# A change to a kernel

A Trainium2 kernel in raw Bass. Each change is traced through the code before it is run; then its result is given, and at the end why.

## The inputs

From the reference program:

~~~python
kernel_name = 'mk_seq_preln_d1_jaxref_r4_5a07e1'
~~~

The reference program's inputs, by name, type and shape:

~~~text
L0_attn_x: float32 [8, 1024, 256]
L0_attn_W_q: float32 [256, 256]
L0_attn_W_k: float32 [256, 256]
L0_attn_W_v: float32 [256, 256]
L0_attn_W_o: float32 [256, 256]
L0_attn_log_c: float32 []
L0_attn_beta: float32 []
L0_attn_attention_bias: float32 []
L0_ffn_kernel: bfloat16 [256, 256]
L0_ffn_input_scale: float32 [1]
L0_ffn_kernel_scale: float32 [1]
L0_ffn_bias: bfloat16 [256]
~~~

## The kernel

This version passes the check below. Parts that the changes do not touch are left out, as marked.

~~~python
from contextlib import ExitStack
import concourse.bass as bass
from concourse import mybir
ALU = mybir.AluOpType
ACT = mybir.ActivationFunctionType
AX = mybir.AxisListType
F32 = mybir.dt.float32
# ... lines 8 to 13 stand in the diff
THETA_MAX = 14.4
EXPONENT_MAX = 60.0
B, S, D = 8, 1024, 256
H, DH = 16, 16
HG, HPG = 4, 4
GT = 4
GTOK = GT * P
NG = B * S // GTOK
NJ = B * HG
KT = S // P
QH = S // GTOK
# ... lines 25 to 31 stand in the diff
    pass
class Steps:
    def __init__(self, eng, sem, start):
        self.eng, self.sem, self.start, self.n = eng, sem, start, 0
    def __call__(self, ins):
        ins.then_inc(self.sem, 1)
        self.n += 1
        self.eng.wait_ge(self.sem, self.start + self.n)
    def mark(self, ins):
        ins.then_inc(self.sem, 1)
        self.n += 1
    def settle(self):
        self.eng.wait_ge(self.sem, self.start + self.n)
# ... lines 45 to 49 left out
def hold(eng, passed):
    eng.sem_inc(passed, 1)
def _sb(nc, ctx, name, shape, dt=F32):
    return ctx.enter_context(nc.sbuf_tensor(name, shape, dt))
def _sem(nc, ctx, name):
    return ctx.enter_context(nc.semaphore(name))
def emit_setup(nc, g):
    with ExitStack() as ctx:
        def sb(name, shape, dt=F32):
            return _sb(nc, ctx, name, shape, dt)
# ... lines 60 to 69 left out
        v_steps, a_steps, to_act, to_dve, g_steps = (
            _sem(nc, ctx, n) for n in ("v_steps", "a_steps", "to_act", "to_dve", "g_steps"))
        with nc.Block() as block:
            @block.sync
            def _(sp):
                for k, a in enumerate((g.log_c, g.beta, g.attention_bias, g.input_scale, g.kernel_scale)):
                    sp.dma_start(srow[0:1, k:k + 1], a.rearrange("(a n) -> a n", a=1)).then_inc(s_in, 16)
                sp.dma_start(brow[:, :], g.ffn_bias.rearrange("(a n) -> a n", a=1)).then_inc(s_in, 16)
                for k, w in enumerate((g.W_q, g.W_k, g.W_v, g.W_o)):
                    sp.dma_start(wraw[:, k], w.rearrange("(c p) d -> p c d", p=P)).then_inc(w_in, 16)
                sp.dma_start(kraw[:, :, :], g.ffn_w.rearrange("(c p) d -> p c d", p=P)).then_inc(k_in, 16)
            @block.gpsimd
            def _(pool):
                step = Steps(pool, g_steps, 0)
                step.mark(pool.memset(g.ident[:, :], 0.0))
                step.mark(pool.memset(g.ident_b[:, :], 0.0))
                step.mark(pool.memset(g.sel[:, :], 0.0))
                pool.memset(ones_r[:, :], 1.0).then_inc(consts, 1)
                pool.memset(ones_rb[:, :], 1.0).then_inc(consts, 1)
                step.settle()
# ... lines 90 to 99 stand in the diff
            @block.tensor
            def _(pe):
                pe.wait_ge(consts, 5)
                pe.wait_ge(s_in, 16 * 6)
                pe.matmul(g.ps[:, 0, 0:5], ones_r[:, :], srow[:, 0:5], start=True, stop=True).then_inc(sc_ps, 1)
                pe.matmul(g.ps[:, 1, 0:D], ones_rb[:, :], brow[:, :], start=True, stop=True).then_inc(sc_ps, 1)
                pe.wait_ge(w_in, 16 * 4)
                for k in range(4):
                    for oc in range(2):
                        for dc in range(2):
                            ins = pe.transpose(g.ps[:, 2 + k, dc * D + oc * P:dc * D + oc * P + P],
                                               wraw[:, k, oc, dc * P:(dc + 1) * P], g.ident[:, :])
                    ins.then_inc(wt_ps, 1)
            @block.scalar
            def _(act):
# ... lines 115 to 120 stand in the diff
                do(2, t[:, 12:13], g.C_SP, ACT.Ln)
                act.wait_ge(to_dve, 3)
                act.activation(t[:, 13:14], t[:, 12:13], ACT.Exp, scale=0.5).then_inc(to_dve, 1)
                do(3, t[:, 16:17], t[:, 15:16], ACT.Ln, bias=1.0)
                act.activation(t[:, 17:18], t[:, 15:16], ACT.Ln, scale=-1.0, bias=1.0).then_inc(to_dve, 1)
                act.activation(g.EAB, t[:, 18:19], ACT.Exp).then_inc(to_dve, 1)
                for k in range(4):
                    act.wait_ge(wt_ps, k + 1)
                    dst = g.wT[:, :, k * D:(k + 1) * D] if k < 3 else g.woT[:, :, :]
# ... lines 130 to 132 left out
            def _(v):
# ... lines 134 to 166 left out
                step(v.memset(g.run_max[:, :], -3.0e38))
def emit_project(nc, g):
# ... lines 169 to 175 stand in the diff
        veps, lnv, rstd, rtmp = (sb(n, [P, GT]) for n in ("veps", "lnv", "rstd", "rtmp"))
        xnT = sb("xnT", [P, 2, GTOK])
        qkv = sb("qkv", [P, GT, 3 * H, DH])
        sq = sb("sq", [P, GT, 3 * H, DH])
        ss, lnss, y, y2 = (sb(n, [P, GT, 3 * H]) for n in ("ss", "lnss", "y", "y2"))
        nrm, e, rp, tn, tt, f, a, kf = (sb(n, [P, GT, 2 * H]) for n in ("nrm", "e", "rp", "tn", "tt", "f", "a", "kf"))
# ... lines 182 to 196 stand in the diff
                sp.dma_start(xt[:, 0], g.x_g[0]).then_inc(x_in[0], 16)
                def group(i, u, last=False):
                    j = 2 * i + u
                    if not last:
                        sp.wait_ge(xn_rdy, j + 1)
# ... lines 202 to 225 stand in the diff
                pe.sem_inc(t_ps, 1)
                def group(i, u):
# ... lines 228 to 243 left out
                        ins.then_inc(qkv_ps, 1)
                    pe.wait_ge(rows_rdy, j + 1)
# ... lines 246 to 266 stand in the diff
                    act.wait_ge(var_rdy, j + 1)
                    step(act.activation(lnv[:, :], veps[:, :], ACT.Ln))
                    act.activation(rstd[:, :], lnv[:, :], ACT.Exp, scale=-0.5).then_inc(rs0_rdy, 1)
                    for dc in range(2):
                        act.wait_ge(xT_ps, 2 * j + dc + 2)
                        act.activation(xnT[:, dc, :], g.ps[:, dc, :], ACT.Copy).then_inc(xT_rdy, 1)
                    for t in range(GT):
                        act.wait_ge(qkv_ps, 4 * j + t + 1)
                        src = g.ps[:, 2 + 2 * (t % 2):4 + 2 * (t % 2), 0:384]
                        act.activation(sq[:, t].rearrange("p (a h) d -> p a (h d)", a=2), src,
                                       ACT.Square).then_inc(qkv_free, 1)
                        act.activation(qkv[:, t].rearrange("p (a h) d -> p a (h d)", a=2), src,
                                       ACT.Copy).then_inc(qkv_free, 1)
                    act.wait_ge(ss_rdy, j + 1)
                    step(act.activation(lnss[:, :, :], ss[:, :, :], ACT.Ln))
                    act.activation(y[:, :, :], lnss[:, :, :], ACT.Exp, scale=-0.5).then_inc(y0_rdy, 1)
                    act.wait_ge(n_rdy, j + 1)
                    act.activation(e[:, :, :], nrm[:, :, :], ACT.Exp, scale=g.M2SC).then_inc(e_rdy, 1)
# ... lines 285 to 292 stand in the diff
            @block.vector
# ... lines 294 to 299 stand in the diff
                for hg in range(HG):
                    v.tensor_scalar(v_rows[:, hg, :, :, DH:DH + 1], qk_rows[:, 0, :, 0:HPG, 17:18], g.EAB, None,
                                    ALU.add).then_inc(d_steps, 1)
# ... lines 303 to 309 stand in the diff
                    step.settle()
                    hold(v, passed_v)
# ... lines 312 to 314 left out
                    v.tensor_scalar(veps[:, :], mv[:, :, 1], EPS, None, ALU.add).then_inc(var_rdy, 1)
# ... lines 316 to 358 left out
                    rq, rk = qk_rows[:, 0], qk_rows[:, 1]
                    v.wait_ge(t_ps, 8 * j + 1)
                    v.tensor_tensor(rq[:, :, :, 0:DH], qkv[:, :, 0:H, :],
                                    f[:, :, 0:H].unsqueeze(3).broadcast_to([P, GT, H, DH]), ALU.mult)
                    v.tensor_tensor(rk[:, :, :, 0:DH], qkv[:, :, H:2 * H, :],
                                    kf[:, :, H:].unsqueeze(3).broadcast_to([P, GT, H, DH]), ALU.mult)
# ... lines 365 to 377 stand in the diff
def emit_attend(nc, g):
# ... lines 379 to 404 stand in the diff
            body(0, first=True)
            with eng.Fori(1, NB - 1) as i:
                body(i)
            body(NB - 1, last=True)
# ... lines 409 to 420 stand in the diff
                    sp.dma_start(g.o_d[bass.ds(j, 1), qh * GTOK:(qh + 1) * GTOK, :].rearrange(
                        "a (t p) f -> p (a t) f", p=P), Os[:, qh].rearrange("p t h w -> p t (h w)")).then_inc(o_out[qh], 16)
                def body(i, first=False, last=False):
                    for u in range(2):
                        j = 2 * i + u
# ... lines 426 to 470 stand in the diff
                    n = SLOTS * i + q
                    pe.wait_ge(exp_done, n + 5)
                    if kt == 0:
                        pe.wait_ge(ot_free, (SLOTS // KT) * i + q // KT + 1)
# ... lines 475 to 477 left out
                    ins.then_inc(pv_done, 1)
                def to_token_rows(x, qh):
                    pe.wait_ge(ot_free, x + 3)
                    pe.wait_ge(os_rdy, x + 1)
# ... lines 482 to 502 stand in the diff
                        if s < SLOTS:
                            if k == 13:
# ... lines 505 to 524 stand in the diff
                    act.wait_ge(pv_done, n + 1)
                    act.activation(W[:, q % 2], U[:, q % 4], ACT.Exp, scale=g.NEGB).then_inc(exp_done, 1)
                def body(i, first=False, last=False):
                    for s in range(SLOTS + (1 if last else 0)):
                        if s < SLOTS:
# ... lines 530 to 536 stand in the diff
                v.sem_inc(ttr_done, 2)
# ... lines 538 to 594 stand in the diff
                v.tensor_scalar(red[:, 0:1], g.run_max[:, :], -U_EXACT, None, ALU.is_gt).then_inc(max_steps, 1)
                v.tensor_scalar(red[:, 1:2], g.NEGB, -EXPONENT_MAX / THETA_MAX, None, ALU.is_lt).then_inc(max_steps, 1)
                v.wait_ge(max_steps, 2 * NB + 2)
                v.tensor_tensor(red[:, 0:1], red[:, 0:1], red[:, 1:2], ALU.add).then_inc(max_steps, 1)
                v.wait_ge(bc_rdy, 2 * HPG * NJ + 1)
                v.tensor_copy(g.flag[:, :], g.ps[0:1, 7, 0:1]).then_inc(max_steps, 1)
def emit_general(nc, g):
# ... lines 602 to 617 stand in the diff
                with eng.Fori(0, NJ) as j:
                    with eng.Fori(0, HPG) as h:
                        with eng.Fori(0, KT) as t:
                            body(j, h, t, (j * HPG + h) * KT + t)
                if stored is not None:
                    eng.wait_ge(stored, 16 * (NJ * HPG * KT + 1))
        with nc.Block() as block:
            @block.sync
# ... lines 626 to 640 stand in the diff
                steps(sp, body, gout)
# ... lines 642 to 688 stand in the diff
                    v.tensor_tensor(T[:, :], X[:, :], Z[:, :], ALU.add).then_inc(v_rdy, 1)
                    v.wait_ge(a_rdy, 3 * n + 2)
                    step(v.tensor_reduce(low[:, :], X[:, :], AX.X, ALU.min))
                    step(v.tensor_scalar(shift[:, :], low[:, :], g.NEGB, -1.0, ALU.mult, ALU.mult))
                    v.sem_inc(v_rdy, 1)
                    v.wait_ge(p_rdy, 3 * n + 2)
                    v.tensor_copy(WT[:, :, :].rearrange("p k q -> p (k q)"),
                                  g.ps[:, 5:7, :].rearrange("p a k -> p (a k)")).then_inc(v_rdy, 1)
# ... lines 697 to 699 left out
def emit_finish(nc, g):
    with ExitStack() as ctx:
        def sb(name, shape, dt=F32):
            return _sb(nc, ctx, name, shape, dt)
# ... lines 704 to 725 left out
        passed_v, passed_sp = (_sem(nc, ctx, "fi_passed_" + n) for n in ("v", "sp"))
        with nc.Block() as block:
            @block.sync
            def _(sp):
                def load(i, j, u):
                    sp.dma_start(xt[:, u], g.x_g[bass.ds(j, 1)].rearrange("a p t d -> (a p) t d")).then_inc(in2[u], 16)
                    for hg in range(HG):
                        sp.dma_start(o_in[:, u, hg].rearrange("p t h w -> p t (h w)"),
                                     g.o_d[bass.ds(4 * i + hg, 1), u * GTOK:(u + 1) * GTOK, :].rearrange(
                                         "a (t p) f -> p (a t) f", p=P)).then_inc(in2[u], 16)
                def group(i, u, last=False):
                    j = 2 * i + u
                    if not last:
                        sp.wait_ge(res_rdy, j + 1)
                        hold(sp, passed_sp)
                        load(i + u, j + 1, 1 - u)
                    sp.wait_ge(res_rdy, j + 2)
                    hold(sp, passed_sp)
                    sp.dma_start(g.out_g[bass.ds(j, 1)].rearrange("a p t d -> (a p) t d"), res[:, u]).then_inc(res_out[u], 16)
# ... lines 745 to 753 left out
            def _(pe):
                pe.sem_inc(xqT_ps, 1)
                def group(i, u):
# ... lines 757 to 781 left out
                with pe.Fori(0, NG // 2) as i:
                    group(i, 0)
# ... lines 784 to 789 stand in the diff
                    act.wait_ge(on_rdy, j + 1)
                    act.activation(sq[:, :, :, :], on[:, :, :, :], ACT.Square).then_inc(osq_rdy, 1)
                    act.wait_ge(oss_rdy, j + 1)
                    step(act.activation(lnss[:, :, :], ss[:, :, :], ACT.Ln))
                    act.activation(y[:, :, :], lnss[:, :, :], ACT.Exp, scale=-0.5).then_inc(oy_rdy, 1)
# ... lines 795 to 803 left out
                    act.activation(yb[:, :, :].rearrange("p (a t) d -> p a (t d)", a=2), g.ps[:, 6:8, :], ACT.Identity,
                                   scale=g.S_OUT).then_inc(yb_rdy, 1)
# ... lines 806 to 809 left out
            def _(v):
# ... lines 811 to 813 left out
                def group(i, u):
# ... lines 815 to 876 left out
def layer_kernel(nc, x, W_q, W_k, W_v, W_o, log_c, beta, attention_bias, ffn_w, input_scale, kernel_scale,
# ... lines 878 to 880 left out
    g.W_q, g.W_k, g.W_v, g.W_o, g.log_c, g.beta, g.attention_bias = W_q, W_k, W_v, W_o, log_c, beta, attention_bias
# ... lines 882 to 889 stand in the diff
        def sb(name, shape, dt=F32):
# ... lines 891 to 897 stand in the diff
        g.bias_b = sb("bias_b", [P, D], BF16)
        g.flag = sb("flag", [1, 1], I32)
        g.run_max = sb("run_max", [P, 1])
        g.ps = root.enter_context(nc.psum_tensor("ps", [P, 8, 512], F32))
# ... lines 902 to 923 left out
    shape = inputs["L0_attn_x"].shape
# ... lines 925 to 928 left out
~~~

## The check

Each version is built for the chip and then run in the instruction-level simulator with its race detector on. The run must end, and the outputs must be finite and agree with the reference within bounds. A version can fail by a data race, a semaphore race, a deadlock, NaN or inf, wrong values, a read of memory that it has not written, or a refusal by the build. The simulator fills memory that was never written with NaN and refuses most reads of bytes that still belong to an earlier tile.

## Change 1, to the kernel above

~~~diff
--- before.py
+++ after.py
@@ -8,6 +8,7 @@
 BF16 = mybir.dt.bfloat16
 I32 = mybir.dt.int32
 P = 128
+ACT_SET = "natural_log_exp_and_others"
 EPS = 1e-5
 U_EXACT = 1100.0
 A_FLOOR = 1e-8
@@ -25,7 +26,9 @@
 VW = DH + 2
 OW = DH + 1
 RU = 19
-RD = 18
+Q_PARTS = (0, 0, 0, 1, 1, 2)
+K_PARTS = (0, 1, 2, 0, 1, 0)
+RS = RU * len(Q_PARTS)
 QPJ = QH * KT
 FLT_MAX = 3.4028234e38
 class Shared:
@@ -90,10 +93,11 @@
                 for m in (g.ident, g.ident_b):
                     pool.affine_select(out=m[:, :], in_=m[:, :], compare_op=ALU.not_equal, fill=1.0, base=0,
                                        pattern=[[-1, P]], channel_multiplier=1).then_inc(consts, 1)
-                for a in range(HPG):
+                for part in range(3):
                     ins = pool.affine_select(out=g.sel[:, :], in_=g.sel[:, :], compare_op=ALU.not_equal, fill=1.0,
-                                             base=-(32 * a + RU - 1), pattern=[[0, P]], channel_multiplier=1)
-                    if a < HPG - 1:
+                                             base=-(RU * Q_PARTS.index(part) + RU - 1), pattern=[[0, P]],
+                                             channel_multiplier=1)
+                    if part < 2:
                         step(ins)
                     else:
                         ins.then_inc(consts, 1)
@@ -115,6 +119,7 @@
                 def do(n, *a, **k):
                     act.wait_ge(to_act, n)
                     act.activation(*a, **k).then_inc(to_dve, 1)
+                act.preload_act_table_set(ACT_SET)
                 do(1, t[:, 8:10], t[:, 6:8], ACT.Exp)
                 act.wait_ge(to_dve, 1)
                 act.activation(t[:, 10:12], t[:, 8:10], ACT.Ln, bias=1.0).then_inc(to_dve, 1)
@@ -169,7 +174,7 @@
     with ExitStack() as ctx:
         def sb(name, shape, dt=F32):
             return _sb(nc, ctx, name, shape, dt)
-        STEPS_PROJECT = 37
+        STEPS_PROJECT = 38
         xt = sb("xt", [P, 2, GT, D])
         xn = sb("xn", [P, GT, D])
         stats, mv = sb("stats", [P, GT, 6]), sb("mv", [P, GT, 2])
@@ -182,15 +187,21 @@
         vg = sb("vg", [P, GT, H])
         qk_rows = sb("qk_rows", [P, 2, GT, H, 32])
         v_rows = sb("v_rows", [P, HG, GT, HPG, VW])
-        qk_T = sb("qk_T", [P, 2, HG, GTOK])
+        parts = sb("parts", [P, 3, 2, HG, GTOK], BF16)
+        rest = sb("rest", [P, 2, HG, GTOK])
+        amax = sb("amax", [P, 3, 2 * H])
+        amax_r, prod = sb("amax_r", [2 * H, 1]), sb("prod", [1, 3 * H])
+        opens = sb("opens", [1, HG], I32)
         (var_rdy, rs0_rdy, xn_rdy, xT_ps, xT_rdy, qkv_ps, qkv_free, sq_rdy, ss_rdy, y0_rdy,
-         n_rdy, e_rdy, rows_rdy, t_ps, t_free, v_out, T_out, d_steps, a1, vrow_rdy) = (
+         n_rdy, e_rdy, rows_rdy, t_ps, v_out, T_out, d_steps, a1, vrow_rdy) = (
             _sem(nc, ctx, n) for n in (
                 "var_rdy", "rs0_rdy", "xn_rdy", "xT_ps", "xT_rdy", "qkv_ps", "qkv_free",
-                "sq_rdy", "ss_rdy", "y0_rdy", "n_rdy", "e_rdy", "rows_rdy", "t_ps", "t_free",
+                "sq_rdy", "ss_rdy", "y0_rdy", "n_rdy", "e_rdy", "rows_rdy", "t_ps",
                 "v_out", "T_out", "pd_steps", "pa_steps", "vrow_rdy"))
+        (hi_rdy, rest_rdy, mid_rdy, low_rdy, amax_rdy, am_ps, open_rdy, open_out) = (
+            _sem(nc, ctx, "pr_" + n) for n in ("hi", "rest", "mid", "low", "amax", "am_ps", "open", "open_out"))
         x_in = [_sem(nc, ctx, f"x_in{u}") for u in range(2)]
-        passed_v, passed_sp = (_sem(nc, ctx, "pr_passed_" + n) for n in ("v", "sp"))
+        passed_v, passed_sp, passed_pe = (_sem(nc, ctx, "pr_passed_" + n) for n in ("v", "sp", "pe"))
         with nc.Block() as block:
             @block.sync
             def _(sp):
@@ -202,24 +213,43 @@
                         hold(sp, passed_sp)
                         sp.dma_start(xt[:, 1 - u],
                                      g.x_g[bass.ds(j + 1, 1)].rearrange("a p t d -> (a p) t d")).then_inc(x_in[1 - u], 16)
-                    sp.wait_ge(t_free, 8 * (j + 1) + 2)
+                    sp.wait_ge(low_rdy, 8 * (j + 1) + 1)
                     hold(sp, passed_sp)
                     for n, dst in ((0, g.qT_d), (1, g.kT_d)):
-                        sp.dma_start(dst[bass.ds(i, 1), :, :, u * GTOK:(u + 1) * GTOK].rearrange(
-                            "b g p t -> p (b g) t"), qk_T[:, n]).then_inc(T_out, 16)
+                        for part in range(3):
+                            sp.dma_start(dst[bass.ds(4 * i, HG), part, :, u * GTOK:(u + 1) * GTOK].rearrange(
+                                "g p t -> p g t"), parts[:, part, n]).then_inc(T_out, 16)
                     sp.wait_ge(vrow_rdy, j + 1)
                     hold(sp, passed_sp)
                     for hg in range(HG):
                         sp.dma_start(g.v_d[bass.ds(4 * i + hg, 1), u * GTOK:(u + 1) * GTOK, :].rearrange(
                             "b (t p) f -> p (b t) f", p=P),
                             v_rows[:, hg].rearrange("p t h w -> p t (h w)")).then_inc(v_out, 16)
+                    if u == 1:
+                        sp.wait_ge(open_rdy, i + 1)
+                        hold(sp, passed_sp)
+                        sp.dma_start(g.open_d[bass.ds(i, 1), :], opens[:, :]).then_inc(open_out, 16)
                 with sp.Fori(0, NG // 2 - 1) as i:
                     group(i, 0)
                     group(i, 1)
                 group(NG // 2 - 1, 0)
                 group(NG // 2 - 1, 1, last=True)
-                sp.wait_ge(T_out, 32 * (NG + 1))
+                sp.wait_ge(T_out, 96 * (NG + 1))
+                sp.wait_ge(open_out, 16 * (B + 1))
                 sp.wait_ge(v_out, 64 * (NG + 1))
+            @block.gpsimd
+            def _(pool):
+                pool.sem_inc(low_rdy, 1)
+                def group(i, u):
+                    j = 2 * i + u
+                    for m in range(8):
+                        if m % 4 == 0:
+                            pool.wait_ge(mid_rdy, 2 * j + m // 4 + 1)
+                        pool.tensor_tensor(parts[:, 2, m // 4, m % 4, :], rest[:, m // 4, m % 4, :],
+                                           parts[:, 1, m // 4, m % 4, :], ALU.subtract).then_inc(low_rdy, 1)
+                with pool.Fori(0, NG // 2) as i:
+                    group(i, 0)
+                    group(i, 1)
             @block.tensor
             def _(pe):
                 pe.sem_inc(xT_ps, 1)
@@ -246,21 +276,27 @@
                     for n in range(2):
                         for hg in range(HG):
                             m = 4 * n + hg
-                            pe.wait_ge(t_free, 8 * j + m + 1)
+                            pe.wait_ge(rest_rdy, 8 * j + m + 1)
                             for t in range(GT):
                                 ins = pe.transpose(
                                     g.ps[:, 6 + m % 2, t * P:(t + 1) * P],
                                     qk_rows[:, n, t, hg * HPG:(hg + 1) * HPG, :].rearrange("p h r -> p (h r)"),
                                     g.ident[:, :])
                             ins.then_inc(t_ps, 1)
+                    if u == 1:
+                        pe.wait_ge(amax_rdy, 2 * i + 1)
+                        pe.transpose(g.ps[0:2 * H, 0, 0:P], amax[:, 2, :], g.ident[:, :]).then_inc(am_ps, 1)
+                        pe.wait_ge(amax_rdy, 2 * i + 2)
+                        hold(pe, passed_pe)
+                        pe.transpose(g.ps[0:1, 1, 0:2 * H], amax_r[:, :], g.ident[0:2 * H, 0:2 * H]).then_inc(am_ps, 1)
                 with pe.Fori(0, NG // 2) as i:
                     group(i, 0)
                     group(i, 1)
             @block.scalar
             def _(act):
+                act.preload_act_table_set(ACT_SET)
                 act.sem_inc(qkv_free, 4)
-                act.sem_inc(t_free, 2)
-                act.sem_inc(T_out, 32)
+                act.sem_inc(T_out, 96)
                 def group(i, u):
                     j = 2 * i + u
                     step = Steps(act, a1, 2 * j)
@@ -285,8 +321,11 @@
                     for m in range(8):
                         act.wait_ge(t_ps, 8 * j + m + 2)
                         if m == 0:
-                            act.wait_ge(T_out, 32 * (j + 1))
-                        act.activation(qk_T[:, m // 4, m % 4, :], g.ps[:, 6 + m % 2, :], ACT.Copy).then_inc(t_free, 1)
+                            act.wait_ge(T_out, 96 * (j + 1))
+                        act.activation(parts[:, 0, m // 4, m % 4, :], g.ps[:, 6 + m % 2, :], ACT.Copy).then_inc(hi_rdy, 1)
+                    for n in range(2):
+                        act.wait_ge(rest_rdy, 8 * j + 4 * n + 6)
+                        act.activation(parts[:, 1, n], rest[:, n], ACT.Copy).then_inc(mid_rdy, 1)
                 with act.Fori(0, NG // 2) as i:
                     group(i, 0)
                     group(i, 1)
@@ -294,6 +333,8 @@
             def _(v):
                 v.sem_inc(xn_rdy, 1)
                 v.sem_inc(v_out, 64)
+                v.sem_inc(rest_rdy, 2)
+                v.sem_inc(open_out, 16)
                 v.memset(qk_rows[:, :, :, :, :], 0.0).then_inc(d_steps, 1)
                 v.wait_ge(d_steps, 1)
                 v.memset(qk_rows[:, 0, :, :, 16:17], 1.0).then_inc(d_steps, 1)
@@ -303,7 +344,7 @@
                 v.wait_ge(d_steps, 2 + HG)
                 def group(i, u):
                     j = 2 * i + u
-                    step = Steps(v, d_steps, 2 + HG + j * STEPS_PROJECT)
+                    step = Steps(v, d_steps, 2 + HG + i * (2 * STEPS_PROJECT + 3) + u * STEPS_PROJECT)
                     v.wait_ge(x_in[u], 16 * (i + 1))
                     for t in range(GT):
                         step.mark(v.bn_stats(stats[:, t, :], xt[:, u, t, :]))
@@ -365,13 +406,30 @@
                     v.tensor_copy(rq[:, :, :, 17], tt[:, :, 0:H])
                     v.tensor_copy(rq[:, :, :, 18], rp[:, :, 0:H])
                     v.scalar_tensor_tensor(rk[:, :, :, 16], tt[:, :, H:], -1.0, rp[:, :, H:], ALU.mult, ALU.mult)
-                    v.tensor_scalar(rk[:, :, :, 17], rp[:, :, H:], -1.0, None, ALU.mult)
-                    v.tensor_scalar(rk[:, :, :, 18], a[:, :, H:], 1.0 / EPS, None, ALU.mult).then_inc(rows_rdy, 1)
+                    v.tensor_scalar(rk[:, :, :, 17], rp[:, :, H:], -1.0, None, ALU.mult).then_inc(rows_rdy, 1)
                     for hg in range(HG):
                         ins = v.tensor_scalar(v_rows[:, hg, :, :, DH + 1], a[:, :, H + hg * HPG:H + (hg + 1) * HPG],
                                               1.0 / EPS, None, ALU.mult)
                     ins.then_inc(vrow_rdy, 1)
-                    assert step.n == STEPS_PROJECT, step.n
+                    for m in range(8):
+                        v.wait_ge(hi_rdy, 8 * j + m + 1)
+                        if m == 0:
+                            v.wait_ge(low_rdy, 8 * j + 1)
+                        v.tensor_tensor(rest[:, m // 4, m % 4, :], g.ps[:, 6 + m % 2, :], parts[:, 0, m // 4, m % 4, :],
+                                        ALU.subtract).then_inc(rest_rdy, 1)
+                    step(v.tensor_reduce(amax[:, u, :], a[:, :, :].rearrange("p t h -> p h t"), AX.X, ALU.max))
+                    if u == 1:
+                        v.tensor_tensor(amax[:, 2, :], amax[:, 0, :], amax[:, 1, :], ALU.max).then_inc(amax_rdy, 1)
+                        v.wait_ge(am_ps, 2 * i + 1)
+                        v.tensor_reduce(amax_r[:, :], g.ps[0:2 * H, 0, 0:P], AX.X, ALU.max).then_inc(amax_rdy, 1)
+                        v.wait_ge(am_ps, 2 * i + 2)
+                        step(v.tensor_copy(prod[:, 0:2 * H], g.ps[0:1, 1, 0:2 * H]))
+                        step(v.tensor_tensor(prod[:, 2 * H:], prod[:, 0:H], prod[:, H:2 * H], ALU.mult))
+                        step(v.tensor_reduce(prod[:, 0:HG], prod[:, 2 * H:].rearrange("p (g h) -> p g h", g=HG), AX.X,
+                                             ALU.max))
+                        v.wait_ge(open_out, 16 * (i + 1))
+                        v.tensor_scalar(opens[:, :], prod[:, 0:HG], EPS, None, ALU.is_gt).then_inc(open_rdy, 1)
+                    assert step.n == STEPS_PROJECT + 3 * u, step.n
                 with v.Fori(0, NG // 2) as i:
                     group(i, 0)
                     group(i, 1)
@@ -379,26 +437,28 @@
     with ExitStack() as ctx:
         def sb(name, shape, dt=F32):
             return _sb(nc, ctx, name, shape, dt)
-        qT, kT = sb("qT", [P, 2, S]), sb("kT", [P, 2, S])
+        qS = sb("qS", [P, 2, HPG, S], BF16)
+        kS = sb("kS", [P, 2, HPG, S], BF16)
         vt = sb("vt", [P, 2, KT, HPG, VW])
-        rqb = sb("rqb", [P, 2, HPG, S])
-        M = sb("M", [P, 2, HPG, GTOK])
+        opens = sb("opens_all", [1, NJ], I32)
+        rqb = sb("rqb", [P, HPG, S])
+        M = sb("M", [P, HPG, GTOK])
         U = sb("U", [P, 4, HPG, GTOK])
         W = sb("W", [P, 2, HPG, GTOK])
         OTs = sb("OTs", [P, 2, GTOK])
         Os = sb("Os", [P, 2, GT, HPG, OW])
         cm = sb("cm", [P, 4 * QPJ])
-        red = sb("red", [P, 2])
-        two, sel_ones = sb("two", [P, 1]), sb("sel_ones", [P, 1])
-        names = ("m_rdy", "d_rdy", "ttr_done", "ln_done", "exp_done", "pv_done", "bc_rdy", "rqb_rdy",
-                 "ot_free", "tb_rdy", "os_rdy", "max_steps", "zeroed")
-        (m_rdy, d_rdy, ttr_done, ln_done, exp_done, pv_done, bc_rdy, rqb_rdy, ot_free, tb_rdy, os_rdy,
-         max_steps, zeroed) = (_sem(nc, ctx, "at_" + n) for n in names)
-        passed_pool, passed_v, passed_sp = (_sem(nc, ctx, "at_passed_" + n) for n in ("pool", "v", "sp"))
+        red, ones_c = sb("red", [P, 2]), sb("ones_c", [P, 1])
+        names = ("d_rdy", "ttr_done", "ln_done", "exp_done", "pv_done", "bc_rdy", "rqb_rdy", "m_rdy",
+                 "ot_free", "tb_rdy", "os_rdy", "max_steps", "zeroed", "opens_in")
+        (d_rdy, ttr_done, ln_done, exp_done, pv_done, bc_rdy, rqb_rdy, m_rdy, ot_free, tb_rdy, os_rdy,
+         max_steps, zeroed, opens_in) = (_sem(nc, ctx, "at_" + n) for n in names)
+        passed_v, passed_sp = (_sem(nc, ctx, "at_passed_" + n) for n in ("v", "sp"))
         in_rdy = [_sem(nc, ctx, f"at_in{u}") for u in range(2)]
         o_out = [_sem(nc, ctx, f"at_o_out{h}") for h in range(2)]
         NB = NJ // 2
         SLOTS = 2 * QPJ
+        IN_UNIT = 16 * (2 * len(Q_PARTS) + 1)
         def split(q):
             return (q // QPJ) % 2, (q % QPJ) // KT, q % KT
         def run(body, eng):
@@ -409,12 +469,14 @@
         with nc.Block() as block:
             @block.sync
             def _(sp):
-                def load(j, u, ij):
-                    src = (g.qT_d.rearrange("b g p s -> (b g) p s"), g.kT_d.rearrange("b g p s -> (b g) p s"))
-                    for buf, d in ((qT, src[0]), (kT, src[1])):
-                        sp.dma_start(buf[:, u, :], d[bass.ds(ij, 1)].rearrange("a p s -> (a p) s")).then_inc(in_rdy[u], 16)
+                def load(j, u):
+                    for buf, d, order in ((qS, g.qT_d, Q_PARTS), (kS, g.kT_d, K_PARTS)):
+                        rows = d.rearrange("j c (h r) s -> j c r h s", h=HPG)
+                        for n, part in enumerate(order):
+                            sp.dma_start(buf[n * RU:(n + 1) * RU, u], rows[bass.ds(j, 1), part, 0:RU].rearrange(
+                                "a r h s -> (a r) h s")).then_inc(in_rdy[u], 16)
                     sp.dma_start(vt[:, u].rearrange("p k h w -> p k (h w)"),
-                                 g.v_d[bass.ds(ij, 1)].rearrange("a (k p) f -> p (a k) f", p=P)).then_inc(in_rdy[u], 16)
+                                 g.v_d[bass.ds(j, 1)].rearrange("a (k p) f -> p (a k) f", p=P)).then_inc(in_rdy[u], 16)
                 def store(j, qh):
                     sp.wait_ge(os_rdy, 2 * j + qh + 2)
                     hold(sp, passed_sp)
@@ -426,45 +488,29 @@
                         if not (last and u == 1):
                             sp.wait_ge(pv_done, QPJ * j + 2)
                             hold(sp, passed_sp)
-                            sp.wait_ge(m_rdy, 2 * QPJ * j)
+                            sp.wait_ge(ttr_done, 2 * QPJ * j + 2)
                             hold(sp, passed_sp)
-                            load(j + 1, 1 - u, j + 1)
+                            load(j + 1, 1 - u)
                         if not (first and u == 0):
                             store(j - 1, 1)
                         store(j, 0)
-                load(0, 0, 0)
+                sp.dma_start(opens[:, :], g.open_d.rearrange("(a b) g -> a (b g)", a=1)).then_inc(opens_in, 16)
+                load(0, 0)
                 run(body, sp)
                 store(NJ - 1, 1)
                 for qh in range(QH):
                     sp.wait_ge(o_out[qh], 16 * NJ)
-            @block.gpsimd
-            def _(pool):
-                def body(i, first=False, last=False):
-                    for s in range(SLOTS):
-                        u, qh, kt = split(s)
-                        j, n = 2 * i + u, SLOTS * i + s
-                        if s % QPJ == 0:
-                            pool.wait_ge(in_rdy[u], 48 * (i + 1))
-                            pool.wait_ge(rqb_rdy, 2 * HPG * (j + 1) + 1)
-                        pool.wait_ge(ttr_done, 2 * n)
-                        hold(pool, passed_pool)
-                        for h in range(HPG):
-                            ins = pool.tensor_scalar(M[:, s % 2, h, :], rqb[:, u, h, qh * GTOK:(qh + 1) * GTOK],
-                                                     vt[:, u, kt, h, DH + 1:DH + 2], 0.0, ALU.min, ALU.max)
-                            if h % 2:
-                                ins.then_inc(m_rdy, 1)
-                run(body, pool)
             @block.tensor
             def _(pe):
                 pe.sem_inc(pv_done, 2)
+                pe.wait_ge(opens_in, 16)
                 def distances(i, s):
                     u, qh, kt = split(s)
                     for pair in range(2):
                         pe.wait_ge(ttr_done, 2 * (SLOTS * i + s) + pair + 1)
                         for h in (2 * pair, 2 * pair + 1):
-                            r = slice(32 * h, 32 * h + RD)
-                            ins = pe.matmul(g.ps[:, h, :], kT[r, u, kt * P:(kt + 1) * P],
-                                            qT[r, u, qh * GTOK:(qh + 1) * GTOK], start=True, stop=True)
+                            ins = pe.matmul(g.ps[:, h, :], kS[0:RS, u, h, kt * P:(kt + 1) * P],
+                                            qS[0:RS, u, h, qh * GTOK:(qh + 1) * GTOK], start=True, stop=True)
                         ins.then_inc(d_rdy, 1)
                 def values(i, q):
                     u, qh, kt = split(q)
@@ -482,21 +528,23 @@
                     for t in range(GT):
                         ins = pe.transpose(g.ps[:, 6, t * P:(t + 1) * P], OTs[:, qh, t * P:(t + 1) * P], g.ident[:, :])
                     ins.then_inc(tb_rdy, 1)
-                def spread_rq(i, u, c):
+                def spread_rq(i, u):
                     j = 2 * i + u
-                    h, qh = c // 2, c % 2
-                    if c == 0:
-                        pe.wait_ge(in_rdy[u], 48 * (i + 1))
-                    pe.wait_ge(rqb_rdy, 2 * HPG * j + c + 1)
-                    r = slice(32 * h, 32 * h + RU)
-                    pe.matmul(g.ps[:, 7, :], g.sel[r, :], qT[r, u, qh * GTOK:(qh + 1) * GTOK],
-                              start=True, stop=True).then_inc(bc_rdy, 1)
+                    is_open = pe.value_load(opens[0:1, bass.ds(j, 1)], min_val=0, max_val=1)
+                    with pe.If(is_open > 0):
+                        for c in range(2 * HPG):
+                            pe.wait_ge(rqb_rdy, 2 * HPG * j + c + 1)
+                            pe.matmul(g.ps[:, 7, :], g.sel[0:RS, :], qS[0:RS, u, c // 2, (c % 2) * GTOK:(c % 2 + 1) * GTOK],
+                                      start=True, stop=True).then_inc(bc_rdy, 1)
+                    with pe.Else():
+                        pe.sem_inc(bc_rdy, 2 * HPG)
                 def body(i, first=False, last=False):
                     for s in range(SLOTS + (3 if last else 0)):
                         k, u = s % QPJ, (s // QPJ) % 2
                         if s < SLOTS:
                             if k == 0:
-                                pe.wait_ge(in_rdy[u], 48 * (i + 1))
+                                pe.wait_ge(in_rdy[u], IN_UNIT * (i + 1))
+                                spread_rq(i, u)
                             distances(i, s)
                         if s >= 3 or not first:
                             values(i, s - 3)
@@ -505,20 +553,17 @@
                                 to_token_rows(4 * i + 2 * u, 0)
                             if k == 5 and (s >= QPJ or not first):
                                 to_token_rows(4 * i + 2 * u - 1, 1)
-                            if 6 <= k < 14 and not (last and u == 1):
-                                spread_rq(i + u, 1 - u, k - 6)
-                for c in range(2 * HPG):
-                    spread_rq(0, 0, c)
                 run(body, pe)
                 to_token_rows(2 * NJ - 1, 1)
                 pe.wait_ge(max_steps, 2 * NB + 3)
-                pe.matmul(g.ps[0:1, 7, 0:1], red[:, 0:1], sel_ones[:, :], start=True, stop=True).then_inc(bc_rdy, 1)
+                pe.matmul(g.ps[0:1, 7, 0:1], red[:, 0:1], ones_c[:, :], start=True, stop=True).then_inc(bc_rdy, 1)
             @block.scalar
             def _(act):
+                act.preload_act_table_set(ACT_SET)
                 act.sem_inc(exp_done, 4)
                 def log(i, s):
                     act.wait_ge(ttr_done, 2 * (SLOTS * i + s) + 4)
-                    act.activation(U[:, s % 4], U[:, s % 4], ACT.Ln, scale=-4.0, bias=two[:, :]).then_inc(ln_done, 1)
+                    act.activation(U[:, s % 4], U[:, s % 4], ACT.Ln, scale=-2.0, bias=1.0).then_inc(ln_done, 1)
                 def power(i, q):
                     n = SLOTS * i + q
                     act.wait_ge(ln_done, n + 1)
@@ -530,7 +575,6 @@
                             log(i, s)
                         if s >= 1 or not first:
                             power(i, s - 1)
-                act.wait_ge(zeroed, 2)
                 run(body, act)
             @block.vector
             def _(v):
@@ -538,57 +582,73 @@
                 v.sem_inc(ot_free, 2)
                 v.sem_inc(rqb_rdy, 1)
                 v.sem_inc(os_rdy, 1)
-                v.memset(two[:, :], 2.0).then_inc(zeroed, 1)
-                v.memset(sel_ones[:, :], 1.0)
+                v.memset(ones_c[:, :], 1.0)
                 v.memset(g.ps[:, 4:6, :], 0.0).then_inc(zeroed, 1)
-                v.wait_ge(zeroed, 2)
-                def clamp(i, s):
+                v.wait_ge(zeroed, 1)
+                v.wait_ge(opens_in, 16)
+                def clamp(i, s, is_open):
+                    u, qh, kt = split(s)
                     n = SLOTS * i + s
                     v.wait_ge(exp_done, n + 1)
+                    v.wait_ge(in_rdy[u], IN_UNIT * (i + 1))
+                    if is_open:
+                        v.wait_ge(ttr_done, 2 * n + 2)
+                        hold(v, passed_v)
+                        for h in range(HPG):
+                            ins = v.tensor_scalar(M[:, h, :], rqb[:, h, qh * GTOK:(qh + 1) * GTOK],
+                                                  vt[:, u, kt, h, DH + 1:DH + 2], None, ALU.min)
+                        ins.then_inc(m_rdy, 1)
+                    else:
+                        v.sem_inc(m_rdy, 1)
                     for pair in range(2):
                         v.wait_ge(d_rdy, 2 * n + pair + 1)
-                        v.wait_ge(m_rdy, 2 * n + pair + 1)
+                        v.wait_ge(m_rdy, n + 1)
                         hold(v, passed_v)
                         hs = slice(2 * pair, 2 * pair + 2)
-                        v.tensor_tensor_reduce(U[:, s % 4, hs, :], M[:, s % 2, hs, :], g.ps[:, hs, :], 1.0, -3.0e38,
+                        factor = M[:, hs, :] if is_open else \
+                            vt[:, u, kt, hs, DH + 1:DH + 2].broadcast_to([P, 2, GTOK])
+                        v.tensor_tensor_reduce(U[:, s % 4, hs, :], factor, g.ps[:, hs, :], 1.0, -3.0e38,
                                                ALU.mult, ALU.max, cm[:, 2 * s + pair:2 * s + pair + 1]).then_inc(ttr_done, 1)
-                def copy_rq(j, u, c):
-                    v.wait_ge(bc_rdy, 2 * HPG * j + c + 1)
-                    if c == 0:
-                        v.wait_ge(m_rdy, 2 * QPJ * (j - 1)) if not isinstance(j, int) or j > 0 else None
-                    h, qh = c // 2, c % 2
-                    v.tensor_copy(rqb[:, u, h, qh * GTOK:(qh + 1) * GTOK], g.ps[:, 7, :]).then_inc(rqb_rdy, 1)
+                def copy_rq(j):
+                    for c in range(2 * HPG):
+                        v.wait_ge(bc_rdy, 2 * HPG * j + c + 1)
+                        v.tensor_copy(rqb[:, c // 2, (c % 2) * GTOK:(c % 2 + 1) * GTOK], g.ps[:, 7, :]).then_inc(rqb_rdy, 1)
+                    v.wait_ge(rqb_rdy, 2 * HPG * (j + 1) + 1)
                 def copy_sums(x, qh):
                     v.wait_ge(pv_done, KT * x + KT + 2)
                     v.tensor_copy(OTs[:, qh, :], g.ps[:, 4 + qh, :]).then_inc(ot_free, 1)
                 def copy_rows(j, qh):
-                    x = 2 * j + qh
-                    v.wait_ge(tb_rdy, x + 1)
+                    v.wait_ge(tb_rdy, 2 * j + qh + 1)
                     v.wait_ge(o_out[qh], 16 * j)
                     v.tensor_copy(Os[:, qh], g.ps[:, 6, :].rearrange("p (t h r) -> p t h r", t=GT, h=HPG)[:, :, :, 0:OW])\
                      .then_inc(os_rdy, 1)
-                def body(i, first=False, last=False):
-                    for s in range(SLOTS):
-                        k, u = s % QPJ, s // QPJ
-                        clamp(i, s)
+                def unit(i, u, is_open, first):
+                    for k in range(QPJ):
+                        clamp(i, QPJ * u + k, is_open)
                         if k == 12:
                             copy_sums(4 * i + 2 * u, 0)
                         if k == 15:
                             copy_rows(2 * i + u, 0)
-                        if s >= QPJ or not first:
+                        if u == 1 or not first:
                             if k == 4:
                                 copy_sums(4 * i + 2 * u - 1, 1)
                             if k == 7:
                                 copy_rows(2 * i + u - 1, 1)
-                        if 7 <= k < 15 and not (last and u == 1):
-                            copy_rq(2 * i + u + 1, 1 - u, k - 7)
+                def body(i, first=False, last=False):
+                    for u in range(2):
+                        j = 2 * i + u
+                        is_open = v.value_load(opens[0:1, bass.ds(j, 1)], min_val=0, max_val=1)
+                        with v.If(is_open > 0):
+                            copy_rq(j)
+                            unit(i, u, True, first)
+                        with v.Else():
+                            v.sem_inc(rqb_rdy, 2 * HPG)
+                            unit(i, u, False, first)
                     v.wait_ge(ttr_done, 2 * SLOTS * (i + 1) + 2)
                     v.tensor_reduce(red[:, 0:1], cm[:, :], AX.X, ALU.max).then_inc(max_steps, 1)
                     v.wait_ge(max_steps, 2 * i + 1)
                     v.tensor_tensor(g.run_max[:, :], g.run_max[:, :], red[:, 0:1], ALU.max).then_inc(max_steps, 1)
                     v.wait_ge(max_steps, 2 * i + 2)
-                for c in range(2 * HPG):
-                    copy_rq(0, 0, c)
                 run(body, v)
                 copy_sums(2 * NJ - 1, 1)
                 copy_rows(NJ - 1, 1)
@@ -602,16 +662,17 @@
     with ExitStack() as ctx:
         def sb(name, shape, dt=F32):
             return _sb(nc, ctx, name, shape, dt)
-        Qs, Ks = sb("Qs", [RU, P]), sb("Ks", [RU, S])
+        Qs, Ks = sb("Qs", [P, P], BF16), sb("Ks", [P, S], BF16)
         Vs = sb("Vs", [P, KT, VW])
+        ones_s, diag = sb("ones_s", [P, P]), sb("diag", [P, KT, P])
         rqc, low, shift = sb("rqc", [P, 1]), sb("low", [P, 1]), sb("shift", [P, 1])
         X, Z, T = sb("X", [P, S]), sb("Z", [P, S]), sb("T", [P, S])
         WT = sb("WT", [P, KT, P])
         Og = sb("Og", [P, OW])
         gin, p_rdy, v_rdy, a_rdy, gout = (_sem(nc, ctx, "ge_" + n) for n in ("in", "p_rdy", "v_rdy", "a_rdy", "out"))
-        run_known = _sem(nc, ctx, "ge_flag_read")
-        gv, ga = _sem(nc, ctx, "ge_v_steps"), _sem(nc, ctx, "ge_a_steps")
-        qrows, krows = (d.rearrange("b g (h r) s -> (b g h) r s", h=HPG) for d in (g.qT_d, g.kT_d))
+        passed_sp = _sem(nc, ctx, "ge_passed_sp")
+        gv, ga, ga_ones = (_sem(nc, ctx, "ge_" + n) for n in ("v_steps", "a_steps", "ones"))
+        GIN = 16 * (2 * len(Q_PARTS) + 1)
         def steps(eng, body, stored=None):
             needed = eng.value_load(g.flag[0:1, 0:1], min_val=0, max_val=2 * P)
             with eng.If(needed > 0):
@@ -626,15 +687,19 @@
             def _(sp):
                 def body(j, h, t, n):
                     sp.wait_ge(gout, 16 * (n + 1))
-                    hold(sp, run_known)
-                    sp.dma_start(Qs[:, :], qrows[bass.ds(j * HPG + h, 1), 0:RU, bass.ds(t * P, P)].rearrange(
-                        "a r s -> (a r) s")).then_inc(gin, 16)
-                    sp.dma_start(Ks[:, :], krows[bass.ds(j * HPG + h, 1), 0:RU, :].rearrange(
-                        "a r s -> (a r) s")).then_inc(gin, 16)
+                    hold(sp, passed_sp)
+                    for c, part in enumerate(Q_PARTS):
+                        sp.dma_start(Qs[c * RU:(c + 1) * RU, :], g.qT_d[bass.ds(j, 1), part, bass.ds(h * 32, RU),
+                                                                     bass.ds(t * P, P)].rearrange(
+                            "a r s -> (a r) s")).then_inc(gin, 16)
+                    for c, part in enumerate(K_PARTS):
+                        sp.dma_start(Ks[c * RU:(c + 1) * RU, :], g.kT_d[bass.ds(j, 1), part, bass.ds(h * 32, RU),
+                                                                     :].rearrange(
+                            "a r s -> (a r) s")).then_inc(gin, 16)
                     sp.dma_start(Vs[:, :, :], g.v_d[bass.ds(j, 1), :, bass.ds(h * VW, VW)].rearrange(
                         "a (k p) w -> p (a k) w", p=P)).then_inc(gin, 16)
-                    sp.wait_ge(v_rdy, 7 * n + 7)
-                    hold(sp, run_known)
+                    sp.wait_ge(v_rdy, 8 * n + 8)
+                    hold(sp, passed_sp)
                     sp.dma_start(g.o_d[bass.ds(j, 1), bass.ds(t * P, P), bass.ds(h * OW, OW)].rearrange(
                         "a p w -> (a p) w"), Og[:, :]).then_inc(gout, 16)
                 sp.sem_inc(gout, 16)
@@ -642,47 +707,57 @@
             @block.tensor
             def _(pe):
                 def body(j, h, t, n):
-                    pe.wait_ge(gin, 48 * (n + 1))
+                    pe.wait_ge(gin, GIN * (n + 1))
+                    pe.wait_ge(v_rdy, 8 * n + 1)
                     for half in range(2):
                         ks = slice(half * 512, (half + 1) * 512)
-                        pe.matmul(g.ps[:, half, :], Qs[0:RD, :], Ks[0:RD, ks], start=True, stop=True)
-                        pe.matmul(g.ps[:, 2 + half, :], g.sel[0:RU, :], Ks[:, ks], start=True, stop=True)
-                    pe.matmul(g.ps[:, 4, 0:1], Qs[:, :], g.sel[0:RU, 0:1], start=True, stop=True).then_inc(p_rdy, 1)
+                        pe.matmul(g.ps[:, half, :], Qs[0:RS, :], Ks[0:RS, ks], start=True, stop=True)
+                        pe.matmul(g.ps[:, 2 + half, :], ones_s[:, :],
+                                  diag[:, 4 * half:4 * half + 4, :].rearrange("p k q -> p (k q)"),
+                                  start=True, stop=True)
+                    pe.matmul(g.ps[:, 4, 0:1], Qs[0:RS, :], g.sel[0:RS, 0:1], start=True, stop=True).then_inc(p_rdy, 1)
                     pe.wait_ge(a_rdy, 3 * n + 3)
                     for k in range(KT):
                         ins = pe.transpose(g.ps[:, 5 + k // 4, (k % 4) * P:(k % 4 + 1) * P], Z[:, k * P:(k + 1) * P],
                                            g.ident[:, :])
                     ins.then_inc(p_rdy, 1)
-                    pe.wait_ge(v_rdy, 7 * n + 6)
+                    pe.wait_ge(v_rdy, 8 * n + 7)
                     for k in range(KT):
                         ins = pe.matmul(g.ps[:, 7, 0:OW], WT[:, k, :], Vs[:, k, 0:OW], start=k == 0, stop=k == KT - 1)
                     ins.then_inc(p_rdy, 1)
                 steps(pe, body)
             @block.scalar
             def _(act):
+                act.preload_act_table_set(ACT_SET)
                 def body(j, h, t, n):
-                    act.wait_ge(v_rdy, 7 * n + 3)
+                    act.wait_ge(v_rdy, 8 * n + 4)
                     act.activation(T[:, :], Z[:, :], ACT.Ln).then_inc(ga, 1)
                     act.wait_ge(ga, n + 1)
                     act.activation(Z[:, :], T[:, :], ACT.Exp, scale=0.5).then_inc(a_rdy, 1)
-                    act.wait_ge(v_rdy, 7 * n + 4)
+                    act.wait_ge(v_rdy, 8 * n + 5)
                     act.activation(X[:, :], T[:, :], ACT.Ln).then_inc(a_rdy, 1)
-                    act.wait_ge(v_rdy, 7 * n + 5)
+                    act.wait_ge(v_rdy, 8 * n + 6)
                     act.wait_ge(a_rdy, 3 * n + 2)
                     act.activation(Z[:, :], X[:, :], ACT.Exp, scale=g.NEGB, bias=shift[:, :]).then_inc(a_rdy, 1)
                 steps(act, body)
             @block.vector
             def _(v):
+                v.memset(ones_s[:, :], 1.0).then_inc(ga_ones, 1)
+                v.wait_ge(ga_ones, 1)
                 def body(j, h, t, n):
                     step = Steps(v, gv, 6 * n)
+                    v.wait_ge(gin, GIN * (n + 1))
+                    for k in range(KT):
+                        ins = v.tensor_scalar(diag[:, k, :], g.ident[:, :], Vs[:, k, DH + 1:DH + 2], None, ALU.mult)
+                    ins.then_inc(v_rdy, 1)
                     v.wait_ge(p_rdy, 3 * n + 1)
                     v.tensor_copy(rqc[:, :], g.ps[:, 4, 0:1]).then_inc(v_rdy, 1)
-                    v.wait_ge(v_rdy, 7 * n + 1)
+                    v.wait_ge(v_rdy, 8 * n + 2)
                     step(v.tensor_scalar(T[:, :], g.ps[:, 2:4, :].rearrange("p a k -> p (a k)"), rqc[:, :], None, ALU.min))
                     step(v.tensor_tensor(T[:, :], T[:, :], g.ps[:, 0:2, :].rearrange("p a k -> p (a k)"), ALU.mult))
                     step(v.tensor_scalar(X[:, :], T[:, :], -2.0, 1.0, ALU.mult, ALU.add))
                     v.tensor_scalar(X[:, :], X[:, :], 1.0 + EPS, None, ALU.max).then_inc(v_rdy, 1)
-                    v.wait_ge(v_rdy, 7 * n + 2)
+                    v.wait_ge(v_rdy, 8 * n + 3)
                     step(v.tensor_scalar(T[:, :], X[:, :], -1.0, None, ALU.add))
                     v.scalar_tensor_tensor(Z[:, :], X[:, :], 1.0, T[:, :], ALU.add, ALU.mult).then_inc(v_rdy, 1)
                     v.wait_ge(a_rdy, 3 * n + 1)
@@ -784,6 +859,7 @@
                     group(i, 1)
             @block.scalar
             def _(act):
+                act.preload_act_table_set(ACT_SET)
                 def group(i, u):
                     j = 2 * i + u
                     step = Steps(act, steps_a, 2 * j)
@@ -882,8 +958,9 @@
     g.ffn_w, g.input_scale, g.kernel_scale, g.ffn_bias = ffn_w, input_scale, kernel_scale, ffn_bias
     g.x_g = x.rearrange("b (u t p) d -> (b u) p t d", t=GT, p=P)
     g.out_g = out.rearrange("b (u t p) d -> (b u) p t d", t=GT, p=P)
-    g.qT_d = nc.dram_tensor("qT_scratch", [B, HG, P, S], F32, kind="Internal").ap()
-    g.kT_d = nc.dram_tensor("kT_scratch", [B, HG, P, S], F32, kind="Internal").ap()
+    g.qT_d = nc.dram_tensor("qT_scratch", [NJ, 3, P, S], BF16, kind="Internal").ap()
+    g.kT_d = nc.dram_tensor("kT_scratch", [NJ, 3, P, S], BF16, kind="Internal").ap()
+    g.open_d = nc.dram_tensor("open_scratch", [B, HG], I32, kind="Internal").ap()
     g.v_d = nc.dram_tensor("v_scratch", [NJ, S, HPG * VW], F32, kind="Internal").ap()
     g.o_d = nc.dram_tensor("o_scratch", [NJ, S, HPG * OW], F32, kind="Internal").ap()
     with ExitStack() as root:
@@ -891,7 +968,7 @@
             return root.enter_context(nc.sbuf_tensor(name, shape, dt))
         g.ident = sb("ident", [P, P])
         g.ident_b = sb("ident_b", [P, P], BF16)
-        g.sel = sb("sel", [P, P])
+        g.sel = sb("sel", [P, P], BF16)
         g.wT = sb("wT", [P, 2, 3 * D])
         g.woT = sb("woT", [P, 2, D])
         g.kq = sb("kq", [P, 2, D], BF16)
~~~

### Trace

1. The hunks, in order.
- Constants: `ACT_SET`; `RD` goes; `Q_PARTS`, `K_PARTS`, `RS` = 19*6 = 114.
- Setup: three selects on `g.sel`; a table preload.
- Project: `qk_T` becomes `parts` (bf16, three pieces) and `rest`. `amax`, `amax_r`, `prod`, `opens` are new, `t_free` goes, and eight semaphores are added. Pool gains a block. PE adds two transposes into banks 0 and 1.
- Attend: `qS`, `kS` hold stacked bf16 rows. The Pool block goes. `rqb` and `M` become single, V and PE branch on `opens`, and Ln becomes `scale=-2.0, bias=1.0`.
- General: stacked operands, `ones_s`/`diag`, and `v_rdy` counts 8 per step instead of 7.
- Finish: a preload. DRAM: bf16 scratch, `open_d`. `g.sel` becomes bf16.

2. `g.sel`. The bases give ones at rows 18, 19*3+18 = 75 and 19*5+18 = 113. These are row 18 of q parts 0, 1 and 2 at their first copies, so the product restores rq = hi+mid+low. `consts` gets 2 + 2 + 1 = 5, matching `pe.wait_ge(consts, 5)`. The g steps wait for 4 and 5 after a settle at 3, which is right.

3. Preload. Does the set lack Square, Copy or Identity? The Trainium skill (ScalarE: Activation LUTs) says this set has both exp and ln and that cheap functions are filler in every set. Its table-generation list places identity and square beside relu and abs. Nothing printed contradicts the set.

4. Bank reuse, project. ACT reads bank 6+m%2 (hi), then V waits `hi_rdy, 8*j+m+1` and subtracts. PE waits `rest_rdy, 8*j+m+1`. With 2 seeded, m=2 at j=0 needs 3, which is `rest` 0 complete. m=0 at j=1 needs 9, so seven rests (0..6), and bank 6 was last read by m=6. ACT's read precedes V's. No two engines meet in a bank.

5. `parts` and `rest`. ACT hi waits `T_out, 96*(j+1)`; six DMAs add 96 and 96 is seeded, so the previous stores are complete. Mid waits `rest_rdy` 8j+4n+6: for j=0, n=0 that is 6 = 2+4; for n=1, 10 = 2+8. Pool waits `mid_rdy` 2j+1 and 2j+2. V overwrites `rest` only after `low_rdy, 8*j+1`, when all eight lows of the previous group are done. Each low followed a mid, so ACT's read is covered too. SP's `low_rdy, 8*(j+1)+1` covers lows, mids and his through that chain. Pool touches SBUF only, as its PSUM rule needs.

6. Cyclic wait at u=1? PE issues all eight row transposes, then waits `amax_rdy, 2*i+1`. V reaches that after eight rests, which need only those transposes, ACT, and the previous group's lows (Pool) and stores (SP). V then waits `am_ps` 2i+1, writes `amax_r`, and PE waits 2i+2. V copies bank 1 after `am_ps` 2i+2. No cycle.
Banks 0 and 1 had been drained by ACT before the qkv matmuls. Bank 0 is read before PE's second wait passes. Bank 1 is read by a stepped copy ahead of V's xn of the next group; PE's wait for that xn is in left-out lines.

7. Step counts. One reduce makes 38; u=1 adds copy, product and reduce, so 3. The start is `i * (2 * STEPS_PROJECT + 3) + u * STEPS_PROJECT`: i=0,u=1 gives 38, i=1,u=0 gives 79 = 38+41. The assert agrees. `open_out` is seeded 16, V waits 16(i+1), and SP ends at 16*(B+1).

8. Row 18 of k is no longer written, so it stays 0 from the memset and q's row 18 adds nothing in the distance product. The six products are hi·hi, hi·mid, hi·low, mid·hi, mid·mid, low·hi. The dropped ones are about 2^-24 relative, like fp32 itself.

9. Meaning of `opens`. The factor is min(rq, a_k/EPS). If every a_q·a_k ≤ EPS, then 1/a_q ≥ a_k/EPS, so the factor is a_k/EPS, exactly what the closed branch takes from `vt[..., DH+1]`. `amax` covers four t, both u and all partitions, and products are per head with a max over four heads. The index 4i+hg matches the `(b g)` flattening in `opens`.

10. Ln. Before, 2-4U; now 1-2U. Every weight changes by 2^(-NEGB), one constant. The value matmul carries a sum column (`OW = DH + 1`), and the general path subtracts its own shift per row, so rows there are already defined only up to scale. The finish's division is left out, but that mixture in the same `o_d` supports cancellation.

11. Attend loads. There are 13 DMAs of 16, so `IN_UNIT` = 208. `rows[..., 0:RU]` is [1,19,4,1024] into `qS[n*19:(n+1)*19, u]`, shape [19,4,1024]. n=5 ends at 114, so `0:RS` is all written. Engine operands start at partition 0. Reuse of the other half waits `pv_done` 16j+2 and `ttr_done` 32j+2: all values, clamps and distances of unit j-1 are over, and its spread came earlier.

12. Branches. PE and V read the same `opens[j]` after `opens_in` 16, so they agree.
Open unit 0: PE c=0 needs `rqb_rdy` 1 (seed) and V copies at `bc_rdy` 1. c=7 needs 8, after seven copies.
Closed: both add 8. Could PE's closed `sem_inc` for unit j+1 meet V's wait of unit j before matmul 7 ends? PE must first pass distances of slot 1 in unit j, which need V's clamp of slot 0, after `copy_rq`. So no.
Unit 31 leaves `bc_rdy` at 256, and the final wait is 257.

13. Can PE block V by spreading for j+1 first? V's slot 15 needs exp of slot 11, whose power waits `pv_done` for value 9. PE has issued value 12 by then. `copy_sums` at k=12 needs value 7 and `copy_rows` at k=15 needs the transpose at k=13. V finishes and copies.

14. `M`: V waits `ttr_done, 2*n+2` (n=0: the seed; n=1: 4) and then `m_rdy, n+1`. In the closed branch, `sem_inc` gives the same count. `rqb` is rewritten only after the unit's clamps, and copying ends on `rqb_rdy` 8(j+1)+1.

15. Removed waits. ACT's `zeroed` wait protected `two`, now gone. Bank 4/5 zeroing reaches PE through V's `zeroed` wait, `ttr_done`, ACT's exp and `exp_done` 5. That closes it.

16. General. `v_rdy` in order: diag 1, rqc 2, X 3, Z 4, T 5, shift 6, WT 7, Og 8; the waits 4, 5, 6 (ACT), 1, 7 (PE) and 8 (SP) fit. Ones times diag puts Vs[q,k] in column 128k+q. Steps stay six. `gin` would climb to 208*1024 = 212992 if this path runs. The Trainium skill's Bass page does not state a limit on a semaphore's count, so some doubt stays.

17. Space. Attend is about 32768+4608+16384+8192+32768+16384+4096+2176 bytes, near 117 KB, far under 208 KiB even with the globals.

18. Weighing. No fault was found. The riskiest access is V's bank 7 and `bc_rdy` hand-over across branches, closed by `pe.wait_ge(ttr_done, ...)` in `distances`. Remaining doubts are the large `gin` count and the unseen finish lines. The forecast is a pass.

Verdict before the run: it passes the check (chance of passing: 80 in 100).

### Result

The version passed the check.

## Why change 1 passed

A near version failed with a data race:

~~~text
RaceCondition: Single-core race (core 0)
WRITE(M) without proper synchronization with prior op READ(M) which is DVE instruction #1656, but this WRITE is only synchronized with DVE instructions through #1655.
Prior Instruction I-4945 : DVE TENSOR_TENSOR_REDUCE_MULT_MAX out=[dt.float32@U_set:[[8192, 128], [1, 1024]], dt.float32@cm_set:[[64, 128], [1, 1]]] in=[dt.float32@M_set:[[2048, 128], [1, 1024]], dt.float32@ps_set:[[4096, 128], [1, 1024]], -300000000000000000000000000000000000000, 1] isa_opcode=174 verify=True op_name=TENSOR_TENSOR_REDUCE_MULT_MAX rd1_en=True subdim=0 shape=CustomDveShape.TTSS imm2=0.0 row=1 perf_max=0 stateful=False 
[cut]
~~~

From that version to this one:

~~~diff
--- before.py
+++ after.py
@@ -593,4 +593,5 @@
                     v.wait_ge(in_rdy[u], IN_UNIT * (i + 1))
                     if is_open:
+                        v.wait_ge(ttr_done, 2 * n + 2)
                         hold(v, passed_v)
                         for h in range(HPG):
~~~

`M` is now one buffer of [P, HPG, GTOK]. V itself fills it, and V's own `tensor_tensor_reduce` pair reads it. Slot n+1's `v.tensor_scalar(M[:, h, :], ...)` therefore overwrites bytes that slot n's reduces read.

The line that holds is `v.wait_ge(ttr_done, 2 * n + 2)`. `ttr_done` starts at 2 and each slot adds 2, so the wait asks for every earlier reduce: 2 at n=0 (the seed), 4 at n=1.

The near version lacks only this line. What remains in slot n before the write is `exp_done, n + 1`, which with a seed of 4 asks for the exp of slot n-4 and, through the `ttr_done` wait of ACT's log before it, reaches back only to the reduces of slot n-3, and `in_rdy`, which concerns loads. Waits already passed in slot n-1 reach further: its `d_rdy` waits cover the reduces of slot n-2, through PE's `ttr_done` wait, and its `m_rdy` wait covers its own fills. None covers the reduces of slot n-1. Its message names a WRITE(M) against a reduce reading `M` with [1, 1024], two heads of 512. Ordering reached DVE #1655 but not #1656, the reader. The reader is likely the first pair of the previous slot, the reduce that directly follows the fills covered by `m_rdy`; the message does not print the writing instruction or the slot.

The deciding rule behind the message: a V write over bytes that an earlier V instruction reads needs a wait that covers that reader's completion, or an explicit drain. In the old kernel `M` had two slots and Pool filled them behind `pool.wait_ge(ttr_done, 2 * n)`. The chip effect of the missing wait is not run.

The trace in hindsight. The forecast was right. Step 14 decided it: it quotes `ttr_done, 2*n+2` with the values 2 and 4, which is the guard that the near version lacks. It says little of why the single `M` needs it, and step 18 ranks the bank 7 and `bc_rdy` hand-over as riskier. Step 1 miscounts: besides the eight semaphores it names, project also gains `passed_pe`, so nine are added. That does not touch the forecast. Recounted: 38 and 41 steps, `IN_UNIT` 208, `bc_rdy` 256 then 257, `gin` 212992. Step 3 rests on the table-generation list for Square. Steps 6, 9 and 10 lean on left-out lines; the result supports them for these inputs. The `gin` doubt in step 16 stays open, since nothing printed shows that the general path ran.

To carry over. When a double buffer filled by another engine becomes a single buffer filled and read by the same Vector queue, check that each refill waits for the count of the last reader, and recount that count with its seed.
